# A change to a kernel

A Trainium2 kernel in raw Bass. Each change is traced through the code before it is run; then its result is given, and at the end why.

## The inputs

From the reference program:

~~~python
kernel_name = 'mk_prb_d1_jaxref_r8_e60e9e'
~~~

The reference program's inputs, by name, type and shape:

~~~text
L0_attn_x: float32 [4, 512, 256]
L0_attn_Wq: float32 [2048, 256]
L0_attn_Wk: float32 [2048, 256]
L0_attn_Wv: float32 [2048, 256]
L0_attn_Wa: float32 [2048, 256]
L0_attn_ba: float32 [2048]
L0_attn_Wb: float32 [16, 256]
L0_attn_bb: float32 [16]
L0_attn_conv_q_w: float32 [2048, 1, 4]
L0_attn_conv_q_b: float32 [2048]
L0_attn_conv_k_w: float32 [2048, 1, 4]
L0_attn_conv_k_b: float32 [2048]
L0_attn_conv_v_w: float32 [2048, 1, 4]
L0_attn_conv_v_b: float32 [2048]
L0_attn_Wg: float32 [2048, 256]
L0_attn_ln_g: float32 [128]
L0_attn_ln_b: float32 [128]
L0_attn_Wo: float32 [256, 2048]
L0_ffn_W_router: float32 [256, 8]
L0_ffn_W_gate: float32 [256, 688]
L0_ffn_W_up: float32 [256, 688]
L0_ffn_W_down: float32 [688, 256]
L0_ffn_sA_gate: float32 [256, 8]
L0_ffn_sB_gate: float32 [8, 688]
L0_ffn_sA_up: float32 [256, 8]
L0_ffn_sB_up: float32 [8, 688]
L0_ffn_sA_down: float32 [688, 8]
L0_ffn_sB_down: float32 [8, 256]
L0_ffn_A_gate: float32 [8, 256, 8]
L0_ffn_B_gate: float32 [8, 8, 688]
L0_ffn_A_up: float32 [8, 256, 8]
L0_ffn_B_up: float32 [8, 8, 688]
L0_ffn_A_down: float32 [8, 688, 8]
L0_ffn_B_down: float32 [8, 8, 256]
L0_ffn_expert_bias: float32 [8]
~~~

## The kernel

This version passes the check below. Parts that the changes do not touch are left out, as marked.

~~~python
from contextlib import ExitStack
import concourse.bass as bass
from concourse import mybir
F32 = mybir.dt.float32
ALU = mybir.AluOpType
ACT = mybir.ActivationFunctionType
AX = mybir.AxisListType
B, T, D, H, DH = 4, 512, 256, 16, 128
NP = B * H
NT = B * T
KC = 4
HALO = KC - 1
E, R, DFF = 8, 8, 688
# ... lines 14 to 18 left out
CH = 512
NCH = NT // CH
# ... lines 21 to 28 left out
LN0 = BB0 + 1
WB0 = LN0 + 2
EB0 = WB0 + 2 * H
WR0 = EB0 + E
NSMALL = WR0 + 2 * E
PT_ = 64
NPC = T // PT_
PC = B * PT_
PSC = PT_ // C
NQ = 3 * H // 4
NJ = 4 * NQ
QB = 6
A_AFTER = [0, 1, None, 2, 3, None, 4, 5, None, 6, 7, None]
NSF = 14
NACC = 3
TAPS = KC - 1
LEVEL = [4, 8, 4, 16, 4, 8, 4, 32]
PT_AT = [0, 1, 2, 3, 5, 6, 7, 8]
N_PT = 12
SUB_AT = [16, 17, 19, 20, 24, 25, 27]
N_SUB = 28
NEST_BEFORE = [1, 2, 3, 4, 5, 6, 7]
EXT_BEFORE = [0, 1, 1, 3, 3, 4, 4, 7]
U_AT = [[0], [1], [2], [3], [5], [6], [7], []]
ADD_AT = [[0, 1], [2, 3], [4, 5], [8, 9], [10, 11], [12, 13], [14, 15], []]
READ_AT = [[], [0, 1], [2, 3], [4, 5], [6, 7, 8], [9, 10], [11, 12, 13], [14, 15]]
PREP_AT = [[], [("g0", 1), ("g4", 1)], [("g2", 0)], [("g0", 0), ("g4", 0)], [("g2", 1)],
           [("gl", 16), ("kt", 0)], [("gl", 8), ("kt", 1)], [("kt", 2), ("kt", 3)]]
KEYS_AT = [None, (4, 1), None, (4, 0), None, (16, 0), (8, 0), None]
GATE_AT = [[], [0, 1, 2], [3, 4, 5], [6, 7], [8, 9, 10], [11, 12], [13, 14, 15], []]
IN_LAST = [("g0", 1), ("g4", 1)]
BY_ACT = ("g2", "g0", "kt")
A_ITEMS = [x for items in PREP_AT for x in items if x[0] in BY_ACT]
D_ITEMS = [x for items in PREP_AT for x in items if x[0] not in BY_ACT]
K_ITEMS = [x for x in KEYS_AT if x]
NA, ND, NK = len(A_ITEMS), len(D_ITEMS), len(K_ITEMS)
A_FIRST, D_FIRST, K_FIRST = 1, 3, 3
def slot_pairs(s):
    u, b = divmod(s, 2)
    return 2 * (u % 2) + b, 4 * (u // 2)
def build(nc, x_tm, wqT, wkT, wvT, waT, wgT, woT, small, w_gate, w_up, w_down, a_gate, b_gate,
          a_up, b_up, a_down, b_down, out):
    def dram(name, shape):
        return nc.dram_tensor(name, shape, F32, kind="Internal").ap()
    base_d = dram("base_d", (NT, D))
    xnT_d = dram("xnT_d", (128, 2 * B * (HALO + T)))
    beta_d = dram("beta_d", (NPC, PSC * NP * C))
    kq_d = dram("kq_d", (NS, 128, 2 * C * NP))
    kb_d = dram("kb_d", (NS, 128, C * NP))
    vas_d = dram("vas_d", (128, NS * NB, 3, BP))
    e_d = dram("e_d", (NS, 128, 7 * NP))
    g_d = dram("g_d", (NS, NB * 32 * NP))
    r_d = dram("r_d", (2, 128 * 520 + 2080))
    o_d = dram("o_d", (NS, 128, NB, BP))
    gate_d = dram("gate_d", (NCH - 1, 128, H * CH))
    with ExitStack() as ctx:
        def sb(name, shape):
            return ctx.enter_context(nc.sbuf_tensor(name, shape, F32))
        def sem(name):
            return ctx.enter_context(nc.semaphore(name))
# ... lines 89 to 105 left out
        XNT_AT = NARENA - 2 * B * (HALO + T)
# ... lines 107 to 112 left out
        W4 = take(4 * 2 * H * DH).rearrange("p (x c n) -> p x c n", x=4, c=2)
# ... lines 114 to 123 left out
        S = take(NP * DH).rearrange("v (p k) -> v p k", p=NP)
        Xf = [take(2 * C * NP)]
        PT32 = take(16 * DH).rearrange("r (g v) -> r g v", g=16)
        KBT = take(16 * DH).rearrange("r (g k) -> r g k", g=16)
# ... lines 128 to 138 left out
        PTL = take(8 * DH)
        GL = {n: take(512) for n in (4, 8, 16)}
        G0 = take(2 * 512).rearrange("r (w x) -> r w x", w=2)
        STR = take(2 * 4 * DH).rearrange("k (s g v) -> k s g v", s=2, g=4)
        TMP = take(6 * NP).rearrange("v (p x) -> v p x", x=6)
        XG = take(2 * CH).rearrange("p (k n) -> p k n", k=2)
        WGA = take(2 * 2 * DH).rearrange("p (c n) -> p c n", c=2)
        assert pos[0] <= XNT_AT, (pos[0], XNT_AT)
        WGB = G2[:, 0:2 * 2 * DH].rearrange("p (c n) -> p c n", c=2)
        GST = [STR[:, 0].rearrange("k g v -> k (g v)"), STR[:, 1].rearrange("k g v -> k (g v)"), G0[:, 1], G0[:, 0]]
# ... lines 149 to 152 left out
        WGT = take(2 * H * DH).rearrange("p (c n) -> p c n", c=2)
        GATEf = [take(H * CH)]
        WO = take(H * D).rearrange("p (h d) -> p h d", h=H)
        OCf = [take(CH * H)]
        BASEC = take(2 * 4 * D).rearrange("p (s q d) -> p s q d", s=2, q=4)
        SQO = take(2 * CH).rearrange("p (s n) -> p s n", s=2)
        RSTD = take(2 * CH).rearrange("p (s n) -> p s n", s=2)
        NRM = take(2 * CH).rearrange("p (s n) -> p s n", s=2)
        Z = take(2 * CH).rearrange("p (s n) -> p s n", s=2)
        centre = take(128)
        OCf.append(take(CH * H))
        GATEf.append(take(H * CH))
# ... lines 165 to 174 left out
        HID = XNf[:, 0:NF * CH].rearrange("p (f t) -> p f t", f=NF)
# ... lines 176 to 185 left out
        XAf = take(2 * CH)
        XAG, XAU = XAf[:, 0:CH], XAf[:, CH:2 * CH]
        SG = take(2 * CH).rearrange("p (s t) -> p s t", s=2)
        SQ = [x.rearrange("p (n d) -> p n d", n=4) for x in (SG.rearrange("p s t -> p (s t)"), XAf)]
        HAD = take(CH)
# ... lines 191 to 198 left out
        PS = ctx.enter_context(nc.psum_tensor("PS", [128, 8 * 512], F32))
        def bank(i, n=512, k=1):
            return PS[:, 512 * i:512 * i + n * k]
# ... lines 202 to 218 left out
        tap_add, silu_done, kb_step, sf_step = sem("tap_add"), sem("silu_done"), sem("kb_step"), sem("sf_step")
        kq_stored, kb_stored, v_stored = sem("kq_stored"), sem("kb_stored"), sem("v_stored")
        a_stored, sf_stored = [[sem(f"{x}_stored{i}") for i in range(2)] for x in ("a", "sf")]
        e_stored, half_bias = sem("e_stored"), sem("half_bias")
        kq_in = [sem(f"kq_in{i}") for i in range(2)]
        kb_in = [sem(f"kb_in{i}") for i in range(2)]
        e_in = [sem(f"e_in{i}") for i in range(2)]
        vas_in = [sem(f"vas_in{i}") for i in range(4)]
        gb_in = [sem(f"gb_in{i}") for i in range(4)]
        o_stored = [sem(f"o_stored{i}") for i in range(4)]
        zeros, g_stored = sem("zeros"), [sem(f"g_stored{i}") for i in range(2)]
        up_psum, s_updated, s_scaled = sem("up_psum"), sem("s_updated"), sem("s_scaled")
        tr_psum, tr_ready, rd_psum, x_read = sem("tr_psum"), sem("tr_ready"), sem("rd_psum"), sem("x_read")
        r_stored, kc_ready = sem("r_stored"), sem("kc_ready")
        pa_full, pa_done, pd_full, pd_done = sem("pa_full"), sem("pa_done"), sem("pd_full"), sem("pd_done")
        p_head, p_ready, p_ext = sem("p_head"), sem("p_ready"), sem("p_ext")
        pt_psum, pt_ready = sem("pt_psum"), sem("pt_ready")
        corr_full, corr_sub, nested = sem("corr_full"), sem("corr_sub"), sem("nested")
        v_add, wg_mul, x_dec, x_sub = sem("v_add"), sem("wg_mul"), sem("x_dec"), sem("x_sub")
        o_step, o_ready = sem("o_step"), sem("o_ready")
        ld_last, ld_wo, centre_ready = sem("ld_last"), sem("ld_wo"), sem("centre_ready")
        gate_psum, gate_raw, gate_ready = sem("gate_psum"), sem("gate_raw"), sem("gate_ready")
        oc_in, gate_in, base_in = [[sem(f"{x}_in{i}") for i in range(2)] for x in ("oc", "gate", "base")]
        xg_in, wga_in, wgb_in = sem("xg_in"), sem("wga_in"), sem("wgb_in")
        early_psum, early_gate, early_stored = sem("early_psum"), sem("early_gate"), [sem(f"early_stored{k}") for k in range(4)]
        cen_psum, squared, var_psum = sem("cen_psum"), sem("squared"), sem("var_psum")
        rstd, normed, gated = sem("rstd"), sem("normed"), sem("gated")
# ... lines 246 to 251 stand in the diff
            return dst, ACC[:, x % NACC].rearrange("p h b (l t) -> p (h b) l t", t=BL)
        def items_of(m, nxt):
            return [x for x in PREP_AT[m] if nxt or x in IN_LAST]
        def a_item(n, x, nxt):
            return n * NA + (A_FIRST + 1 + [y for y in A_ITEMS if nxt or y in IN_LAST].index(x))
        def d_item(n, x):
            return n * ND + (D_FIRST + 1 + D_ITEMS.index(x))
        def k_item(n, x):
            return n * NK + (K_FIRST + 1 + K_ITEMS.index(x))
        def chunks(engine, chunk):
            with engine.Fori(0, NS // 4 - 1) as i:
                for q in range(4):
                    chunk(i * 4 + q, i * 2 + q // 2, q % 2, True, True, (i, q))
            for c in range(2):
                chunk(NS - 4 + c, NS // 2 - 2, c, True, True, None)
            chunk(NS - 2, NS // 2 - 1, 0, True, False, None)
            chunk(NS - 1, NS // 2 - 1, 1, False, False, None)
        @block.sync
        def _(sp):
            for c in range(4):
                sp.dma_start(XIN[:, 4 * c:4 * c + 4, :], x_v[:, 4 * c:4 * c + 4, :]).then_inc(ld_x[c], 16)
            n_ffn = 0
            for dst, src in ((WG, w_gate.rearrange("(c p) f -> p c f", p=128)),
                             (WU, w_up.rearrange("(c p) f -> p c f", p=128)),
                             (AG, a_gate.rearrange("(c p) l -> p c l", p=128)),
                             (AU, a_up.rearrange("(c p) l -> p c l", p=128)),
# ... lines 278 to 295 left out
            with sp.Fori(0, NCH) as c:
                for q in range(4):
                    sp.wait_ge(base_ready, c * 4 + q + 1)
                    sp.dma_start(base_d[bass.ds(c * CH + 128 * q, 128), :], BASE[:, q % 2, :]).then_inc(base_stored[q % 2], 16)
# ... lines 300 to 302 left out
            with sp.Fori(0, NPC) as c:
                two = bass.ds(c * PSC, PSC)
                blocks = bass.ds(c * (PSC * NB), PSC * NB)
                sp.wait_ge(kb_stored, c * 16 + 16)
                sp.dma_start(KBST, beta_d[bass.ds(c, 1), :].to_broadcast([128, PSC * NP * C])).then_inc(beta_in, 16)
# ... lines 308 to 326 left out
                sp.dma_start(e_d[two].rearrange("s v x -> v s x"), EST.rearrange("v (s x) -> v s x", s=PSC)).then_inc(e_stored, 16)
            def at(n):
                return slice(n, n + 1) if isinstance(n, int) else bass.ds(n, 1)
            def load_kq(n, c):
                sp.dma_start(KQf[c], kq_d[at(n)].rearrange("s k x -> k (s x)")).then_inc(kq_in[c], 16)
            def load_kb(n, c):
                sp.dma_start(KB[c].rearrange("k p t -> k (p t)"), kb_d[at(n)].rearrange("s k x -> k (s x)")).then_inc(kb_in[c], 16)
                sp.dma_start(EX[c].rearrange("v r p -> v (r p)"), e_d[at(n)].rearrange("s v x -> v (s x)")).then_inc(e_in[c], 16)
            def load_vas(n, m):
                sp.dma_start(VAS[:, m % 4].rearrange("v r p t -> v (r p t)"), vas_d[:, at(n * NB + m)].rearrange("v l r x -> v (l r x)")).then_inc(vas_in[m % 4], 16)
            def load_gb(n, m):
                sp.wait_ge(g_stored[m // 4], n * 64 + 64)
                sp.dma_start(GB[:, m % 2].rearrange("v p s e t -> v (p s e t)"),
                             g_d[at(n), 32 * NP * m:32 * NP * (m + 1)].to_broadcast([128, 32 * NP])).then_inc(gb_in[m % 2], 16)
            def store_products(w, item):
                sp.wait_ge(pa_done, item)
                for s in range(4):
                    rows = r_d[w:w + 1, 520 * s:520 * s + 32 * 2072].rearrange("o (r x) -> (o r) x", x=2072)[:, 0:512]
                    sp.dma_start(rows, G0[s:128:4, w]).then_inc(r_stored, 16)
            def gather(n, w, count):
                sp.wait_ge(r_stored, count)
                for j in range(4):
                    src = r_d[w:w + 1, 16576 * j:16576 * j + 32 * 520].rearrange("o (r x) -> (o r) x", x=520)[:, 0:512]
                    dst = g_d[at(n), 32 * NP * 4 * w:32 * NP * 4 * (w + 1)].rearrange("o (a j r x) -> (o j) a r x", a=8, j=4, r=32)
                    sp.dma_start(dst[j], src.rearrange("r (a z) -> a r z", z=64)[:, :, 0:8]).then_inc(g_stored[w], 16)
            for stored in a_stored + sf_stored + [kq_stored, kb_stored, v_stored, e_stored]:
                sp.wait_ge(stored, 16 * NPC + 16)
# ... lines 354 to 360 stand in the diff
            def load_wga(q):
                sp.dma_start(WGA, wg_v[:, :, DH * 4 * q:DH * (4 * q + 2)]).then_inc(wga_in, 16)
            load_xg(128 * (NCH - 1) + HALO)
            load_wga(0)
            def load_outputs(c):
                sp.dma_start(OCf[c % 2].rearrange("v (s x) -> v s x", s=4), o_d[4 * c:4 * c + 4].rearrange("s v l x -> v s (l x)")).then_inc(oc_in[c % 2], 16)
# ... lines 367 to 374 stand in the diff
                        sp.dma_start(gate_d[bass.ds(it, 1), :, lo:lo + CH].rearrange("c v x -> (c v) x"), GST[k]).then_inc(early_stored[k], 16)
                        if k == 1:
                            load_wga((q + 1) % 4)
                    if q == 3:
                        load_xg(it * -128 + (128 * (NCH - 2) + HALO))
                if not nxt:
                    sp.wait_ge(x_read, 1 + n * 16)
                    sp.dma_start(WGT, wgT.rearrange("(c p) n -> p c n", p=128)).then_inc(ld_last, 16)
                    sp.wait_ge(corr_full, n * 9 + 2)
                    sp.dma_start(WO, woT.rearrange("(h p) d -> p h d", p=128)).then_inc(ld_wo, 16)
                for m in range(NB):
                    if m == 4 and not nxt:
                        sp.wait_ge(pd_full, d_item(n, ("g4", 1)))
                        sp.wait_ge(pa_full, a_item(n, ("g0", 1), nxt))
                        load_outputs(0)
                    if m == 2:
                        gather(n, 1, n * 128 + 128)
                    if m == 4 and nxt:
                        gather(n + 1, 0, n * 128 + 192)
                    if m == 4 and nxt:
                        sp.wait_ge(pd_full, d_item(n, ("g4", 1)))
                        sp.wait_ge(corr_full, n * 9 + 2)
                        if nxt2:
                            load_kq(n + 2, c)
                        else:
                            sp.dma_start(XNTf, xnT_d).then_inc(xnT_in, 16)
                    sp.wait_ge(o_step, n * 24 + 3 * m + 1)
                    if m < NB - 2:
                        load_gb(n, m + 2)
                    elif nxt:
                        load_gb(n + 1, m + 2 - NB)
                    sp.wait_ge(o_ready, n * NB + m + 1)
                    sp.dma_start(o_d[at(n)][:, :, m].rearrange("s v x -> v (s x)"), VAS[:, m % 4, 1].rearrange("v p t -> v (p t)")).then_inc(o_stored[m % 4], 16)
                    if m == 1:
                        store_products(1, a_item(n, ("g0", 1), nxt))
                    elif m == 3 and nxt:
                        store_products(0, a_item(n, ("g0", 0), nxt))
                    if m < 4 or nxt:
                        sp.wait_ge(o_stored[m % 4], n * 32 + (16 * (m // 4) + 16))
                        load_vas(n if m < 4 else n + 1, (m + 4) % NB)
                if nxt2:
                    sp.wait_ge(pa_full, n * NA + A_FIRST + NA)
                    sp.wait_ge(s_scaled, n * 16 + 16)
                    sp.wait_ge(p_ext, n * 7 + 7)
                    sp.wait_ge(nested, n * 7 + 7)
                    load_kb(n + 2, c)
            chunks(sp, chunk)
# ... lines 422 to 425 left out
            sp.wait_ge(xg_in, 16 * (NCH - 1) + 16)
            sp.wait_ge(wga_in, 16 * (NS - 4) + 16)
            def load_base(c):
                sp.dma_start(BASEC[:, c % 2], base_d.rearrange("(b c t) d -> c t b d", b=B, c=NCH)[c]).then_inc(base_in[c % 2], 16)
            def load_gates(c):
                sp.dma_start(GATEf[c % 2], gate_d[NCH - 1 - c]).then_inc(gate_in[c % 2], 16)
# ... lines 432 to 435 left out
            for c in range(NCH):
                if c + 2 < NCH:
# ... lines 438 to 444 left out
                if c + 2 < NCH:
                    sp.wait_ge(out_stored, c * 64 + 64)
                    load_base(c + 2)
            sp.wait_ge(out_stored, NCH * 64)
        @block.gpsimd
        def _(pool):
# ... lines 451 to 456 left out
            nc.gpsimd.memset(XNT[:, :, :, 0:HALO], 0.0).then_inc(consts, 1)
            nc.gpsimd.memset(eps[:, 1:2], 1e-5 / DH).then_inc(consts, 1)
# ... lines 459 to 513 left out
            def chunk(n, i, c, nxt, nxt2, early):
# ... lines 515 to 536 left out
        def _(act):
# ... lines 538 to 549 left out
            def transposed(c):
                for k in range(2):
                    act.wait_ge(xnT_psum, 2 * c + k + 1)
                    nc.scalar.copy(XNT[:, k, c, HALO:HALO + T], bank(2 * c + k)).then_inc(xnT_ready, 1)
# ... lines 554 to 566 left out
            nc.scalar.activation(SC[:, :, :], bank(0, 128).rearrange("p (n e) -> p n e", n=NX), ACT.Sigmoid).then_inc(scores, 1)
            for b in range(B):
                bt = BT[:, T * b:T * (b + 1)]
                act.wait_ge(beta_psum, b + 1)
                nc.scalar.activation(bt, bank((5 + b) % 8)[0:H, :], ACT.Sigmoid, bias=BB).then_inc(beta_ready, 1)
                act.wait_ge(beta_ready, 2 * b + 1)
                nc.scalar.mul(bt, bt, 1.0 / DH).then_inc(beta_ready, 1)
            for i in range(4):
                act.wait_ge(wT_psum, i + 1)
                nc.scalar.copy(WT[0:LR, CH * i:CH * (i + 1)], bank(1 + i)[0:LR, :]).then_inc(wT_ready, 1)
            with act.Fori(0, NCH) as c:
                for f in range(NF):
# ... lines 579 to 581 left out
                    nc.scalar.activation(SG[0:FT[f], f % 2, :], bank(2 * (f % 2))[0:FT[f], :], ACT.Sigmoid).then_inc(gu_sig, 1)
# ... lines 583 to 591 left out
            with act.Fori(0, NPC) as c:
                def last_tap(x, h):
# ... lines 594 to 596 left out
                    raw = bank(g % QB, B * (HALO + PT_)).rearrange("p (b n) -> p b n", b=B)
                    nc.scalar.activation(ACC[:, x % NACC, h], raw[:, :, HALO:HALO + PT_], ACT.Identity, bias=CB[:, w, hh:hh + 1],
# ... lines 599 to 622 left out
                for x in range(NQ):
                    act.wait_ge(silu_done, c * NQ + x + 1)
                    for h in range(4):
# ... lines 626 to 628 left out
                        elif h == 1 and x > 0:
# ... lines 630 to 647 left out
            def key_copy(c, L, half):
# ... lines 649 to 651 left out
                elif L == 8:
# ... lines 653 to 656 left out
            def evac(what, which, bk, count):
# ... lines 658 to 661 left out
                elif what == "kt":
# ... lines 663 to 695 left out
            def gate_sigmoid(q, count):
                act.wait_ge(gate_raw, count)
                g = GATE[0][:, 4 * q:4 * q + 4, :]
                nc.scalar.activation(g, g, ACT.Sigmoid).then_inc(gate_ready, 1)
            def chunk(n, i, c, nxt, nxt2, early):
# ... lines 701 to 708 left out
                def state_copy(s):
                    act.wait_ge(tr_psum, n * 16 + s + 1)
                    if early and s < 2:
                        act.wait_ge(early_stored[s], n * 16 + 16)
                    nc.scalar.copy(STR[:, s % 2].rearrange("k g v -> k (g v)"), bank(6)).then_inc(tr_ready, 1)
                def read_copy(s):
                    j, g0 = slot_pairs(s)
                    act.wait_ge(rd_psum, n * 16 + s + 1)
                    if s == 0:
                        act.wait_ge(o_ready, n * NB + 1)
                    dst = X[d].rearrange("v l (g j) e t -> v j g l (e t)", j=4)[:, j, g0:g0 + 4]
                    nc.scalar.copy(dst, bank(7).rearrange("v (g l o x) -> v o g l x", g=4, l=NB, o=2)[:, j % 2]).then_inc(x_read, 1)
                def corr_copy(m):
                    L = LEVEL[m]
                    for k in range((L + 7) // 8):
                        act.wait_ge(pt_psum, n * N_PT + PT_AT[m] + k + 1)
                        if L == 32:
                            dst, src = PT32[:, 4 * k:4 * k + 4].rearrange("r g v -> r (g v)"), bank(k)
                        else:
                            w = min(64 * L, 512)
                            dst, src = PTL[:, 512 * k:512 * k + w], bank(2 + k, w)
                        nc.scalar.copy(dst, src).then_inc(pt_ready, 1)
                for m in range(NB):
                    reads = READ_AT[m] if nxt else []
                    keys = KEYS_AT[m] if nxt or m == 1 else None
                    evacs = [(x, b) for b, x in enumerate(items_of(m, nxt)) if x[0] in BY_ACT]
                    def next_evac():
                        if evacs:
                            x, b = evacs.pop(0)
                            what, w = x
                            if what == "g0":
                                act.wait_ge(r_stored, n * 128 + 64)
                                if early:
# ... lines 742 to 747 stand in the diff
                                act.wait_ge(r_stored, n * 128 + 64)
                            nc.scalar.activation(GST[k], bank(6 + k % 2), ACT.Sigmoid).then_inc(early_gate, 1)
                    if m == 1:
                        act.wait_ge(e_in[c], i * 16 + 16)
                    if reads:
                        decay(reads[0])
                    if keys:
                        act.wait_ge(corr_full, n * 9 + 2 + m)
                        if m == 3:
                            act.wait_ge(kb_in[d], (i + c) * 16 + 16)
                        key_copy(c if m == 1 else d, *keys)
                    for k, s in enumerate(reads):
                        if k == 0 and len(reads) > 1:
                            decay(reads[1])
                        state_copy(s)
                        if k == 0 and len(reads) > 2:
                            decay(reads[2])
                        if k > 0 and m not in (1, 3):
                            next_evac()
                        read_copy(s)
                    while evacs:
                        next_evac()
                    if m < NB - 1 or nxt:
                        corr_copy(m)
                    for h in ([] if nxt else GATE_AT[m]):
                        if h == 0:
                            act.wait_ge(o_ready, n * NB)
                        act.wait_ge(gate_psum, h + 1)
                        nc.scalar.copy(GATE[0][:, h, :], bank(4 + h % 4)).then_inc(gate_raw, 1)
                        if h % 4 == 3:
                            gate_sigmoid(h // 4, h + 1)
            chunks(act, chunk)
            for s in range(4):
                act.wait_ge(o_stored[s], 32 * NS)
            for g in range(NCH * H + 1):
                if g < NCH * H:
                    act.wait_ge(cen_psum, g + 1)
                    nc.scalar.activation(SQO[:, g % 2, :], bank(g % 3), ACT.Square).then_inc(squared, 1)
                j = g - 1
                if j >= 0:
                    act.wait_ge(var_psum, j + 1)
                    if j >= 2:
                        act.wait_ge(normed, j - 1)
                    nc.scalar.activation(RSTD[:, j % 2, :], bank(4 + j % 2), ACT.Abs_reciprocal_sqrt, bias=eps[:, 1:2], scale=1.0 / DH).then_inc(rstd, 1)
        @block.vector
        def _(dve):
# ... lines 794 to 852 left out
            with dve.Fori(0, NCH) as c:
                wt = WT[0:LR, bass.ds(c * CH, CH)]
# ... lines 855 to 865 left out
                for q in range(4):
                    dve.wait_ge(ffn_psum, c * 4 + q + 1)
                    dve.wait_ge(base_stored[q % 2], c * 32 + 16 * (q // 2) + 16)
                    tt(BASE[:, q % 2, :], bank(6 + q % 2, D), XIN[:, bass.ds(c * 4 + q, 1), :].rearrange("p a d -> p (a d)"), ALU.add).then_inc(base_ready, 1)
            for _ in range(QB):
                nc.vector.nop().then_inc(job_free, 1)
            with dve.Fori(0, NPC) as c:
                for x in range(NQ):
                    w = x * 3 // NQ
                    for pair in range(2):
                        for i in range(TAPS):
                            for h in (2 * pair, 2 * pair + 1):
# ... lines 878 to 884 left out
                                raw = bank(g % QB, B * (HALO + PT_)).rearrange("p (b n) -> p b n", b=B)
# ... lines 886 to 905 left out
            def chunk(n, i, c, nxt, nxt2, early):
                Xc = X[c]
                def head_sub(b, hf):
                    dst = Xc[:, b, 32 * hf:32 * hf + 32].rearrange("v (g j) e t -> v g j (e t)", j=4)
                    src = PS[:, 2048 * (1 - hf):2048 * (2 - hf)].rearrange("v (j g l x) -> v l g j x", j=4, g=8, l=NB)[:, b]
                    dve.wait_ge(corr_full, n * 9 + 1 + hf)
# ... lines 912 to 914 left out
                def level_sub(m, k):
# ... lines 916 to 918 left out
                    dve.wait_ge(corr_full, n * 9 + 2 + m + 1)
# ... lines 920 to 932 left out
                def far_decay(lo, hi, factor):
                    xs = Xc[:, lo:hi].rearrange("v l p e t -> v l p (e t)")
                    tt(xs, xs, factor.unsqueeze(1).unsqueeze(3).to_broadcast([128, hi - lo, NP, 2 * BL]), ALU.mult).then_inc(nested, 1)
                for m in range(NB):
# ... lines 937 to 989 left out
                    elif LEVEL[m - 1] == 16:
# ... lines 991 to 998 left out
                    elif LEVEL[m - 1] == 16:
# ... lines 1000 to 1014 left out
                    for bk, (what, w) in enumerate(items_of(m, nxt)):
                        if what == "g4":
                            key_mask(GL[4][:, 256 * w:256 * (w + 1)], bk, 4, d_item(n, (what, w)))
                        elif what == "gl":
# ... lines 1019 to 1024 left out
                    if m < NB - 1:
# ... lines 1026 to 1032 left out
                        elif m == 3:
# ... lines 1034 to 1047 left out
                    elif m == 4:
# ... lines 1049 to 1054 left out
                    elif m == 5 and nxt:
# ... lines 1056 to 1058 left out
                    elif m == 6 and nxt:
# ... lines 1060 to 1066 left out
            nc.vector.tensor_scalar(centre, ident[:, :], -1.0 / DH, None, ALU.add).then_inc(centre_ready, 1)
# ... lines 1068 to 1073 left out
            for g in range(NCH * H + 1):
                if g >= H + 2 and g % H == 2:
                    add_base(g // H - 1)
                if g < NCH * H:
# ... lines 1078 to 1082 left out
                if j >= 0:
# ... lines 1084 to 1087 left out
                    elif c > 0 and h == 0:
# ... lines 1089 to 1092 left out
            add_base(NCH - 1)
        @block.tensor
        def _(pe):
            mm = nc.tensor.matmul
# ... lines 1097 to 1103 left out
            def router(c):
                pe.wait_ge(xnT_ready, 2 * c + 2)
                for i in range(4 * c, 4 * c + 4):
                    at = HALO + 128 * (i % 4)
                    for k in range(2):
                        ins = mm(bank(0)[:, E * i:E * (i + 1)], XNT[:, k, c, at:at + 128], WR[:, k, :], start=(k == 0), stop=(k == 1))
# ... lines 1110 to 1116 left out
            for b in range(B):
                if b == 3:
                    pe.wait_ge(scores, 1)
                for k in range(2):
                    ins = mm(bank((5 + b) % 8)[0:H, :], WB[:, k, :], XNT[:, k, b, HALO:HALO + T], start=(k == 0), stop=(k == 1))
# ... lines 1122 to 1130 left out
            with pe.Fori(0, NCH) as c:
                xs = [XNT[:, k, bass.ds(c, 1), HALO:HALO + T].rearrange("p a n -> p (a n)") for k in range(2)]
                for j, a in enumerate((AG, AU)):
                    pe.wait_ge(had_ready, c + 1)
                    for k in range(2):
                        ins = mm(bank(4 + j)[0:LR, :], a[:, k, :], xs[k], start=(k == 0), stop=(k == 1))
                    ins.then_inc(xa_psum, 1)
                for f in range(NF):
# ... lines 1139 to 1141 left out
                    for j, (w, b, xa) in enumerate(((WG, BG, XAG), (WU, BU, XAU))):
                        o = bank(2 * (f % 2) + j)[0:FT[f], :]
                        for k in range(2):
                            mm(o, w[:, k, fs], xs[k], start=(k == 0), stop=False)
                        if f == 0:
                            pe.wait_ge(xa_ready, c * 2 + j + 1)
                        ins = mm(o, b[0:LR, fs], xa[0:LR, :], start=False, stop=True)
                    ins.then_inc(gu_psum, 1)
                for f in range(NF):
                    pe.wait_ge(hid_ready, c * NF + f + 1)
                    ins = mm(bank(5)[0:LR, :], AD[0:FT[f], f, :], HID[0:FT[f], f, :], start=(f == 0), stop=(f == NF - 1))
                ins.then_inc(had_psum, 1)
                for q in range(4):
                    if q >= 2:
                        pe.wait_ge(base_ready, c * 4 + q - 1)
                    for f in range(NF):
                        mm(bank(6 + q % 2, D), HID[0:FT[f], f, 128 * q:128 * (q + 1)], WD[0:FT[f], f, :], start=(f == 0), stop=False)
                    if q == 0:
                        pe.wait_ge(had_ready, c + 2)
                    mm(bank(6 + q % 2, D), HAD[0:LR, 128 * q:128 * (q + 1)], BD[0:LR, :], start=False, stop=True).then_inc(ffn_psum, 1)
            pe.wait_ge(base_ready, NX)
            pe.wait_ge(ld_attn, 16 * 4)
            with pe.Fori(0, NPC) as c:
                def project(dst, w, h, halo):
                    for kt in range(2):
                        ins = mm(dst.rearrange("p (b n) -> p b n", b=B), W4[:, w, kt, DH * h:DH * (h + 1)],
                                 XNT[:, kt, :, bass.ds(c * PT_ + (HALO - halo), halo + PT_)], start=(kt == 0), stop=(kt == 1))
                    return ins
                for x in range(NQ):
                    for h in range(4):
                        g = 4 * x + h
                        pe.wait_ge(job_free, c * NJ + g + 1)
                        project(bank(g % QB, B * (HALO + PT_)), x * 3 // NQ, 4 * (x % (NQ // 3)) + h, HALO).then_inc(job_full, 1)
# ... lines 1175 to 1185 left out
            def chunk_products(h, c, bk):
                for g in range(8):
                    for j in range(4):
                        p = 4 * (8 * h + g) + j
                        ins = mm(bank(bk)[32 * j:32 * j + 32, 64 * g:64 * (g + 1)].rearrange("r (l x) -> r l x", l=NB), KB[c][:, p, :],
                                 KQ[1 - c][:, :, p].rearrange("k l e t -> k l (e t)"), start=True, stop=True)
                ins.then_inc(pa_full, 1)
            def level_products(what, w, c, bk, kc_count):
# ... lines 1194 to 1203 left out
                for s, (first, l0) in enumerate(parts):
                    for g in range(G):
                        for j in range(4):
# ... lines 1207 to 1209 left out
                            ins = mm(bank(bk)[32 * j:32 * j + 32, to:to + 64].rearrange("r (l x) -> r l x", l=nl), PTL[:, at:at + 32],
                                     KQ[c][:, l0:l0 + nl, p0:p0 + size].rearrange("k l p e t -> k l (p e t)"), start=True, stop=True)
                ins.then_inc(pa_full if what == "g0" else pd_full, 1)
            def carried(hf):
                for g in range(8):
                    for j in range(4):
                        rows = slice(32 * j, 32 * j + 32)
                        a = 8 * hf + g
                        ins = mm(bank(4 * (1 - hf) + j)[:, 64 * g:64 * (g + 1)], PT32[rows, a, :], G2[rows, 64 * a:64 * (a + 1)], start=True, stop=True)
                ins.then_inc(corr_full, 1)
            pe.wait_ge(job_free, NPC * NJ + QB)
            pe.wait_ge(a_free, NPC * H // 2 + 2)
            pe.wait_ge(kq_in[0], 16)
            level_products("g0", 0, 0, 0, 1)
            level_products("g4", 0, 0, 1, 1)
            pe.wait_ge(pa_done, 1)
            level_products("gl", 16, 0, 0, 2)
            pe.wait_ge(pd_done, 1)
            level_products("gl", 8, 0, 1, 3)
            pe.wait_ge(zeros, 5)
            pe.wait_ge(pd_done, 3)
            for hf in range(2):
                carried(hf)
            def gate(h, c, b):
                for kt in range(2):
                    ins = mm(bank(b).rearrange("p (b n) -> p b n", b=B), WGT[:, kt, DH * h:DH * (h + 1)],
                             XNT[:, kt, :, bass.ds(c * 128 + HALO, 128)], start=(kt == 0), stop=(kt == 1))
                ins.then_inc(gate_psum, 1)
            def chunk(n, i, c, nxt, nxt2, early):
                d = 1 - c
                def state_transposes(s):
                    j, g0 = slot_pairs(s)
                    pe.wait_ge(s_scaled, n * 16 + s + 1)
                    if s > 0:
                        pe.wait_ge(tr_ready, n * 16 + s)
                    elif early:
                        pe.wait_ge(early_gate, n * 4 + 3)
                    for gi in range(4):
                        ins = nc.tensor.transpose(bank(6)[:, 128 * gi:128 * (gi + 1)], S[:, 4 * (g0 + gi) + j, :], ident[:, :])
                    ins.then_inc(tr_psum, 1)
                def reads_of(s):
                    j, g0 = slot_pairs(s)
                    pe.wait_ge(tr_ready, n * 16 + s + 1)
                    if s == 0:
                        pe.wait_ge(kq_in[d], (i + 1 + c) * 16)
                        if early:
                            pe.wait_ge(early_gate, n * 4 + 4)
                    else:
                        pe.wait_ge(x_read, 1 + n * 16 + s)
                    for gi in range(4):
                        p0 = 4 * (g0 + gi) + j // 2 * 2
                        ins = mm(bank(7)[:, 128 * gi:128 * (gi + 1)].rearrange("v (l x) -> v l x", l=NB), STR[:, s % 2, gi, :],
                                 KQ[d][:, :, p0:p0 + 2].rearrange("k l p e t -> k l (p e t)"), start=True, stop=True)
                    ins.then_inc(rd_psum, 1)
                def update(u):
                    if u == 0:
                        pe.wait_ge(corr_sub, n * N_SUB + 8)
                    else:
                        pe.wait_ge(s_updated, n * 16 + 2 * u)
                    for gi in range(4):
                        for b in range(2):
                            j, g0 = slot_pairs(2 * u + b)
                            rows = slice(32 * j, 32 * j + 32)
                            ins = mm(bank(4 + b)[:, 128 * gi:128 * (gi + 1)], PT32[rows, g0 + gi, :], KBT[rows, g0 + gi, :], start=True, stop=True)
                    ins.then_inc(up_psum, 1)
                def corr_transposes(m):
                    L = LEVEL[m]
                    P = {4: P4, 8: P8, 16: P16, 32: P32}[L].rearrange("v p t -> v (p t)")
                    pe.wait_ge(p_head, n * NB + m + 1)
                    pe.wait_ge(p_ready, n * NB + m + 1)
                    pe.wait_ge(corr_sub, n * N_SUB + (16 if m == 0 else N_SUB if m == NB - 1 else SUB_AT[m]))
                    if m % 2 == 1:
                        pe.wait_ge(p_ext, n * 7 + EXT_BEFORE[m])
                    first = 0 if L == 32 else 2
                    for g in range(L // 2):
                        ins = nc.tensor.transpose(bank(first + g // 4)[:, 128 * (g % 4):128 * (g % 4 + 1)], P[:, 128 * g:128 * (g + 1)], ident[:, :])
                        if g % 4 == 3 or g == L // 2 - 1:
                            ins.then_inc(pt_psum, 1)
                def corrections(m):
                    L = LEVEL[m]
                    G = L // 2
                    s = {4: m // 2, 8: m // 4, 16: 0}[L]
                    pe.wait_ge(pt_ready, n * N_PT + PT_AT[m] + (L + 7) // 8)
                    for g in range(G):
                        for j in range(4):
                            rows = slice(32 * j, 32 * j + 32)
                            ins = mm(bank(j)[:, 64 * g:64 * (g + 1)], PTL[rows, 128 * g:128 * (g + 1)], GL[L][rows, 64 * (s * G + g):64 * (s * G + g + 1)], start=True, stop=True)
                    ins.then_inc(corr_full, 1)
                def prep(m, bk, x):
                    what, w = x
                    if bk == 0 or what == "g4":
                        pe.wait_ge(corr_sub, n * N_SUB + (16 if m == 0 else N_SUB if m == NB - 1 else SUB_AT[m]))
                    if what == "kt":
                        key_transposes(w, c, bk)
                    elif what == "g2":
                        if w == 0:
                            pe.wait_ge(kq_in[d], (i + 1 + c) * 16)
                            pe.wait_ge(kb_in[c], i * 16 + 16)
                        chunk_products(w, c, bk)
                    else:
                        level_products(what, w, c if m == 1 else d, bk, k_item(n, KEYS_AT[m]))
                def prep_taken(m):
                    for x in items_of(m, nxt):
                        if x[0] in BY_ACT:
# ... lines 1314 to 1321 stand in the diff
                        else:
                            if k == 2:
                                pe.wait_ge(wgb_in, n * 16 + 16)
                            if k >= 2:
                                pe.wait_ge(early_gate, n * 4 + k - 1)
                        w = (WGA, WGB)[k // 2]
                        for kt in range(2):
                            ins = mm(bank(6 + k % 2), w[:, kt, DH * (k % 2):DH * (k % 2 + 1)], XG[:, kt, :], start=(kt == 0), stop=(kt == 1))
                        ins.then_inc(early_psum, 1)
                def keep_awake(count):
                    for _ in range(count):
                        mm(bank(7), ident[:, :], PT32[:, 0:4].rearrange("r g v -> r (g v)"), start=True, stop=True)
                for m in range(NB):
                    reads = READ_AT[m] if nxt else []
                    preps = list(enumerate(items_of(m, nxt)))
# ... lines 1337 to 1347 stand in the diff
                        state_transposes(s)
                        if k == 0 and updates:
                            update(updates[0])
                        elif preps:
                            prep(m, *preps.pop(0))
                        reads_of(s)
                    for x in preps:
                        prep(m, *x)
                    if m == NB - 1:
                        prep_taken(m)
                    if m < NB - 1 or nxt:
                        corr_transposes(m)
                    if m == 3 and nxt:
                        update(4)
                    if m < NB - 1:
                        prep_taken(m)
                        corrections(m)
                        for h in ([] if nxt else GATE_AT[m]):
                            if h == 0:
                                pe.wait_ge(ld_last, 16)
                                pe.wait_ge(xnT_in, 16)
                                pe.wait_ge(corr_sub, n * N_SUB + 8)
                            if h >= 4:
                                pe.wait_ge(gate_raw, h - 3)
                            gate(h, 0, 4 + h % 4)
                    elif nxt:
                        pe.wait_ge(x_read, 1 + n * 16 + 16)
                        for hf in range(2):
                            pe.wait_ge(pt_ready, n * N_PT + PT_AT[m] + 2 * hf + 2)
                            carried(hf)
            chunks(pe, chunk)
# ... lines 1379 to 1383 left out
            for g in range(NCH * H + 3):
                if g < NCH * H:
# ... lines 1386 to 1390 left out
                    mm(bank(g % 3).rearrange("v (b l t) -> v b l t", b=B, t=BL), centre, OC[c % 2][:, h], start=True, stop=True).then_inc(cen_psum, 1)
                j = g - 1
                if 0 <= j < NCH * H:
# ... lines 1394 to 1396 left out
                    mm(bank(4 + j % 2), ones[:, :], SQO[:, j % 2, :], start=True, stop=True).then_inc(var_psum, 1)
                j = g - 3
                if j >= 0:
# ... lines 1400 to 1403 left out
                    for q in range(4):
                        ins = mm(bank(6 + q // 2)[:, D * (q % 2):D * (q % 2 + 1)], Z[:, j % 2, 128 * q:128 * (q + 1)], WO[:, h, :],
                                 start=(h == 0 and q % 2 == 0), stop=(h == H - 1), skip_group_check=True)
                    ins.then_inc(y_step, 1)
def kernel(**inputs):
# ... lines 1409 to 1416 left out
    def per_head(v):
        return np.moveaxis(v.reshape(H, DH, -1), 0, -1).reshape(DH, -1)
# ... lines 1419 to 1426 left out
    small = np.concatenate(
        [per_head(attn(f"conv_{t}_w").reshape(H * DH, KC)) for t in "qkv"]
# ... lines 1429 to 1431 left out
    arrays = {
        "x_tm": attn("x").reshape(NT, D),
        "wqT": attn("Wq").T, "wkT": attn("Wk").T, "wvT": attn("Wv").T, "waT": attn("Wa").T,
        "wgT": attn("Wg").T, "woT": attn("Wo").T, "small": small,
# ... lines 1436 to 1448 left out
~~~

## The check

Each version is built for the chip and then run in the instruction-level simulator with its race detector on. The run must end, and the outputs must be finite and agree with the reference within bounds. A version can fail by a data race, a semaphore race, a deadlock, NaN or inf, wrong values, a read of memory that it has not written, or a refusal by the build. The simulator fills memory that was never written with NaN and refuses most reads of bytes that still belong to an earlier tile.

## Change 1, to the kernel above

~~~diff
--- before.py
+++ after.py
@@ -246,6 +246,7 @@
         y_step, fin, out_stored = sem("y_step"), sem("out_tile"), sem("out_stored")
         block = ctx.enter_context(nc.Block())
         x_v = x_tm.rearrange("(n p) d -> p n d", p=128)
+        wg_v = wgT.rearrange("(c p) n -> p c n", p=128)
         def silu_of(x):
             pp = slice(16 * (x % 4), 16 * (x % 4) + 16)
             dst = VST[:, pp] if x >= 2 * NQ // 3 else KQST[:, pp, :, 1 - x // 4, :]
@@ -354,7 +355,6 @@
             sp.wait_ge(job_full, NPC * NJ)
             sp.wait_ge(a_full, NPC * H // 2)
             sp.wait_ge(xnT_stored, 16)
-            wg_v = wgT.rearrange("(c p) n -> p c n", p=128)
             xn_v = xnT_d.rearrange("p (k b n) -> p k b n", k=2, b=B)
             def load_xg(col):
                 sp.dma_start(XG.rearrange("p k (b n) -> p k b n", b=B), xn_v[:, :, :, bass.ds(col, 128)]).then_inc(xg_in, 16)
@@ -367,8 +367,6 @@
             def chunk(n, i, c, nxt, nxt2, early):
                 if early:
                     it, q = early
-                    sp.wait_ge(corr_full, n * 9 + 2)
-                    sp.dma_start(WGB, wg_v[:, :, DH * (4 * q + 2):DH * (4 * q + 4)]).then_inc(wgb_in, 16)
                     for k in range(4):
                         sp.wait_ge(early_gate, n * 4 + k + 1)
                         lo = CH * (4 * q + k)
@@ -742,6 +740,9 @@
                                     act.wait_ge(early_stored[3 - w], n * 16 + 16)
                             evac(what, w, b, a_item(n, x, nxt))
                     if m == 0 and early:
+                        q = early[1]
+                        act.wait_ge(corr_full, n * 9 + 1)
+                        act.dma_start(WGB, wg_v[:, :, DH * (4 * q + 2):DH * (4 * q + 4)]).then_inc(wgb_in, 16)
                         for k in range(4):
                             act.wait_ge(early_psum, n * 4 + k + 1)
                             if k == 2:
@@ -1314,8 +1315,8 @@
                             pe.wait_ge(pa_done, a_item(n, x, nxt))
                         else:
                             pe.wait_ge(pd_done, d_item(n, x))
-                def early_gates():
-                    for k in range(4):
+                def early_gates(ks):
+                    for k in ks:
                         if k == 0:
                             pe.wait_ge(xg_in, early[0] * 16 + 16)
                             pe.wait_ge(wga_in, n * 16 + 16)
@@ -1337,11 +1338,13 @@
                     if m == 1 or m == 3:
                         preps.reverse()
                     updates = U_AT[m] if nxt else []
+                    if m == 0 and early:
+                        early_gates([0])
                     if not reads:
                         for u in updates:
                             update(u)
                     if m == 0 and early:
-                        early_gates()
+                        early_gates([1, 2, 3])
                     elif m == 0 and nxt:
                         keep_awake(3)
                     for k, s in enumerate(reads):
~~~

### Trace

1. The diff, hunk by hunk.
 - Hunks 1 and 2: `wg_v` moves from the sync block to the enclosing scope. It is a DRAM view only.
 - Hunk 3: sync loses `wait_ge(corr_full, n*9+2)` and the DMA into `WGB` (= `G2[:, 0:512]`), with its `wgb_in` increment.
 - Hunk 4: the scalar engine, at `m == 0 and early`, waits `corr_full >= n*9+1`, then issues that DMA with `wgb_in` += 16.
 - Hunk 5: `early_gates(ks)` takes a list. The gates write banks 6 and 7.
 - Hunk 6: the tensor engine runs `early_gates([0])` before `update(0)`, and `early_gates([1, 2, 3])` after it.

2. `wg_v`. The name is now defined before any block body and is used by `load_wga` in sync and by the new DMA. The slice is `DH*(4q+2):DH*(4q+4)`, at q=3 columns 1792:2048 of H*DH = 2048. The shape [128, 2, 256] matches `WGB`. It is a plain copy without a cast, from the scalar queue, which the Trainium skill's DMA page counts as HWDGE. This closes.

3. `corr_full` counts. The prologue runs `carried(0)` and `carried(1)`, giving 2. Each chunk adds 7 from `corrections` (m = 0..6) and 2 from `carried` at m = 7, so 9. At the start of chunk n, `carried(0)` brings the count to 9n+1 and `carried(1)` to 9n+2: 1 and 2 for n=0, 10 and 11 for n=1, 235 and 236 for n=26.

4. Does the weaker wait 9n+1 let the DMA overwrite `G2` while it is read? `carried(hf)` reads `G2[rows, 64*a:64*(a+1)]` with `a = 8*hf + g`. For hf=0 that is columns 0..511, for hf=1 columns 512..1023. `WGB` covers 0..511 only. The increment sits on the last matmul of hf=0, and matmuls complete in program order. The remaining reader, hf=1, is disjoint. This closes.

5. Older accesses to `WGB`. Gates k=2 and 3 of the chunk before read it, and the scalar engine waited for `early_psum` through `n*4+4` there, which follows those matmuls. The previous DMA landed before k=2, through `wgb_in`. The `g2` copies into `G2` come from the scalar engine at m=2 and m=4; the tensor engine waits `pa_done` for them in `prep_taken` and later does `carried`, so 9n+1 follows them. Later `g2` copies of this chunk stand behind all four `early_psum` waits. This closes.

6. Could the wait for `wgb_in` be stuck? The scalar DMA needs only `carried(0)` of the preceding chunk, whose `pt_ready` comes from `corr_copy(7)`, already issued. The DMA precedes the loop over k, so gate 0's sigmoid waits on nothing circular. The tensor engine needs `wgb_in >= 16n+16` at k=2, and all increments now come from one engine, one in flight at a time because each is waited on before gate 2. No cycle and no mixed count is visible.

7. Sync without its wait. It next waits `early_gate >= 4n+1` and stores `GST[0]`. `load_wga` at k=1 follows `early_gate` 4n+2, after both `WGA` gates have been evacuated. The later `corr_full` waits stay in place. This closes.

8. Gate 0 moved ahead of `update(0)`. Before the change, m=0 had `reads = READ_AT[0] = []`, so `update(U_AT[0][0])` ran first, with `pe.wait_ge(corr_sub, n * N_SUB + 8)`, and the gates followed. Now gate 0 comes first. Its only waits are `xg_in >= early[0]*16+16` and `wga_in >= 16n+16`. It writes `bank(6 + 0 % 2)` = bank 6, all 128 partitions and 512 columns, with `start=(kt == 0)`.

9. What does bank 6 hold then? `carried(hf)` writes `bank(4*(1-hf)+j)`. For hf=0, j=0..3, these are banks 4, 5, 6 and 7. The vector engine reads them in `head_sub(b, 0)`: `src = PS[:, 2048:4096]`, rearranged `(j g l x)` and indexed by l=b. Each of the 8 values of b reads 16 columns in 512 spread over all four banks, bank 6 (j=2) among them. `head_sub` waits `corr_full >= 9n+1`. The eight hf=0 subtractions are what `corr_sub >= 28n+8` stands for, and that wait was the release of banks 4 to 7.

10. Does anything else order gate 0 after those reads?
 - n=0: `xg_in` 16 and `wga_in` 16 come from `load_xg` and `load_wga(0)`, which sync issues after the projection-phase waits. Neither involves `corr_sub`. The tensor engine goes from prologue `carried(1)` straight to gate 0.
 - n=1: `wga_in >= 32` comes from `load_wga(1)`, issued after `early_gate >= 2` in chunk 0, long before the carried products of chunk 1. `xg_in` stays at 16.
 - n=4, q=0: `xg_in >= 32` comes from the `load_xg` after `early_gate >= 16` in chunk 3, again well before chunk 4.
 - The end of the preceding chunk waits `x_read`, `pt_ready` and `corr_sub` of that chunk (through 28n of the new numbering), none past 28n.
 So no wait between `carried(0)` and gate 0 covers subtractions 28n+1..28n+8.

11. Timing. After `carried(0)` only the 32 small matmuls of `carried(1)` and their `pt_ready` wait stand in front of gate 0. The vector engine meanwhile has eight PSUM-source subtractions over banks 4 to 7. Gate 0 can thus write bank 6 while or before it is read. The Trainium skill's PSUM page calls a tensor write against a vector access of one bank and quadrant a collision, and says the hardware does not arbitrate. The data would also be lost: state corrections for j=2 would receive gate values.

12. The remaining gates. Gate 1 writes bank 7 and follows `update(0)`, so it stands behind `corr_sub` 28n+8. Gates 2 and 3 wait for `early_gate` of 4n+1 and 4n+2 before reusing their banks. `update(0)` writes banks 4 and 5 behind its own wait. `state_transposes(0)` waits `early_gate` 4n+3. Only gate 0 is exposed.

13. Weighing. The DMA move is consistent: its half-range wait matches the columns. The reordering of gate 0 leaves its write to bank 6 unordered with the vector reads of the carried products, from the first early chunk on, on every schedule as far as ordering goes. Nothing there hangs, so the race detector should report it before any comparison of values. The forecast is a data race in PSUM bank 6 between gate 0's matmul and `head_sub(b, 0)`.

Verdict before the run: it fails with a data race (chance of passing: 3 in 100).

### Result

The version failed with a data race.

~~~text
PsumBankConflict: PSUM bank conflict (core 0): PE WRITE(PS) and the earlier DVE READ(PS) both use PSUM bank 6, partitions 0-31, and nothing orders them: the earlier instruction is DVE instruction #1293 and engine PE is only synchronized with DVE instructions through #1284.
Prior Instruction I-6532 : DVE TensorTensor wait:S[corr_full]>=R[DVE_tmp_6508] out=[dt.float32@arena_set+11776:[[52512, 128], [1, 256]]] in=[dt.float32@arena_set+11776:[[52512, 128], [1, 256]], dt.float32@PS_set+2104:[[4096, 128], [64, 8], [512, 4], [1, 8]]] op=AluOpType.subtract  update:S[corr_sub]++1
Current Instruction I-12211 :  PE Matmult wait:S[wga_in]>=R[PE_tmp_12208] out=[dt.float32@PS_set+3072:[[4096, 128], [1, 512]]] in=[dt.float32@arena_set+46848:[[52512, 128], [1, 512]], dt.float32@arena_set+47872:[[52512, 128], [1, 128]]] start_tensor_calc=True stop_tensor_calc=False tile_size=(128, 128) tile_position=(0, 0) 
~~~

## Trying a fix

Step 9 already found this fault and step 10 showed that no wait covers it. The message's PE Matmult waiting on `wga_in` is gate 0, at PS element 3072 = 6 * 512, bank 6. The DVE TensorTensor #1293 starts at 2104 and steps 512 four times, so it reads banks 4 to 7; PE knows DVE only through #1284.

~~~diff
--- before.py
+++ after.py
@@ -1319,4 +1319,5 @@
                     for k in ks:
                         if k == 0:
+                            pe.wait_ge(corr_sub, n * N_SUB + 8)
                             pe.wait_ge(xg_in, early[0] * 16 + 16)
                             pe.wait_ge(wga_in, n * 16 + 16)
~~~

Gate 0 now waits for the same `corr_sub` count, `n * N_SUB + 8`, that releases banks 4 to 7 for `update(0)`, and still runs ahead of it. As far as the printed lines show, the eight subtractions depend only on earlier products, so no cycle is added, and no count changes. The remaining risk is a fault hidden behind the first, in the moved DMA into `WGB`; its columns 0 to 511 are released by `carried(0)`, and `wgb_in` keeps one increment in flight. A pass is very likely. Chance of passing: 92 in 100.

The patched version passed the check.

The run confirms that gate 0 needed the release at `corr_sub` 28n+8; the patched version was not run on a chip. The patch cures the fault without excess order, since each of the eight subtractions reads bank 6, so the last of them does too, whichever it is. Gate 0 still precedes `update(0)` but gives up its overlap with those subtractions. The moved `WGB` DMA passed together with this wait. The forecast's "depend only on earlier products" rests partly on left-out lines of `head_sub`, and the order of its calls, on which the meaning of the count 28n+8 rests, is left out too.

## Why change 1 failed

Before the change, gate 0 had no wait of its own for the vector reads of bank 6. It was protected by its place after `update(0)`, because the tensor engine first passed `pe.wait_ge(corr_sub, n * N_SUB + 8)` there.

The deciding rule comes from the Trainium skill's PSUM page: a TensorE write and a VectorE access of one bank and quadrant at the same time collide, without arbitration. On a chip (not run) the harm comes when the two overlap, and also when the write comes before the read, which then takes gate values.

The trace in hindsight. Steps 8 to 10 decided it: gate 0 now comes before the `corr_sub` wait, bank 6 is among the subtraction's sources, and no other wait covers it.

Step 9 is false where it says each b "reads 16 columns in 512". The pattern takes 8 groups times 8 columns, which is 64 in each of four banks, 256 in all. The finding does not depend on it.

Step 3's example n=26 names a chunk that does not exist. `load_outputs(c)` takes `o_d[4 * c:4 * c + 4]` for each of the NCH = 2048/512 = 4 output chunks, so `NS` is 16 and n ends at 15. Its "Each chunk adds" is also too wide: the last chunk has `nxt` false and runs no `carried`, so it adds only 7. The formulas 9n+1 and 9n+2 are right, and the finding depends on neither slip.

The patched version keeps the scalar engine's `WGB` DMA with its 9n+1 wait, and it passed. That agrees with steps 4 to 6, though no run tested the move alone.

To carry over. When a matmul is moved ahead of another on the tensor engine, check whether the passed instruction's wait also released the PSUM bank the moved one writes, and look for another wait covering the earlier readers.
